# A change to a kernel

A Trainium2 kernel in raw Bass. Each change is traced through the code before it is run; then its result is given, and at the end why.

## The inputs

From the reference program:

~~~python
kernel_name = 'mk_seq_preln_d2_jaxref_r8_4c46e1'
~~~

The reference program's inputs, by name, type and shape:

~~~text
L0_attn_x: float32 [4, 1024, 128]
L0_attn_ln1_g: float32 [128]
L0_attn_ln1_b: float32 [128]
L0_attn_ln2_g: float32 [128]
L0_attn_ln2_b: float32 [128]
L0_attn_rms_in_w: float32 [128]
L0_attn_Wq: float32 [128, 128]
L0_attn_Wk: float32 [128, 128]
L0_attn_Wv: float32 [128, 256]
L0_attn_conv_q_w: float32 [128, 4]
L0_attn_conv_k_w: float32 [128, 4]
L0_attn_conv_v_w: float32 [256, 4]
L0_attn_Wa: float32 [128, 4]
L0_attn_dt_bias: float32 [4]
L0_attn_A_log: float32 [4]
L0_attn_Wb: float32 [128, 4]
L0_attn_Wg: float32 [128, 256]
L0_attn_o_norm_w: float32 [64]
L0_attn_Wo: float32 [256, 128]
L0_attn_W2: float32 [128, 128]
L0_attn_b2: float32 [128]
L0_ffn_gate_w: float32 [128, 8]
L0_ffn_exp_gate: float32 [8, 128, 176]
L0_ffn_exp_up: float32 [8, 128, 176]
L0_ffn_exp_down: float32 [8, 176, 128]
L0_ffn_sh_gate: float32 [2, 128, 176]
L0_ffn_sh_up: float32 [2, 128, 176]
L0_ffn_sh_down: float32 [2, 176, 128]
L1_attn_Wq: float32 [128, 128]
L1_attn_bq: float32 [128]
L1_attn_Wdown: float32 [128, 32]
L1_attn_bdown: float32 [32]
L1_attn_Wup: float32 [32, 256]
L1_attn_bup: float32 [256]
L1_attn_Wout: float32 [128, 128]
L1_attn_bout: float32 [128]
L1_ffn_router_w: float32 [128, 8]
L1_ffn_router_b: float32 [8]
L1_ffn_w1: float32 [8, 128, 512]
L1_ffn_b1: float32 [8, 512]
L1_ffn_w2: float32 [8, 512, 128]
L1_ffn_b2: float32 [8, 128]
L1_ffn_ow1: float32 [128, 512]
L1_ffn_ob1: float32 [512]
L1_ffn_ow2: float32 [512, 128]
L1_ffn_ob2: float32 [128]
~~~

## The kernel

This version passes the check below. Parts that the changes do not touch are left out, as marked.

~~~python
import numpy as np
import concourse.bass as bass
from concourse import mybir
from contextlib import ExitStack
F32 = mybir.dt.float32
I32 = mybir.dt.int32
U32 = mybir.dt.uint32
ALU = mybir.AluOpType
ACT = mybir.ActivationFunctionType
AX = mybir.AxisListType
B, T, D = 4, 1024, 128
P = 128
STEPS = T // P
TILES = B * STEPS
H, KD, VD, TAPS = 4, 32, 64, 4
# ... lines 16 to 23 left out
NETBANKS = 3
HEADS, HD, LATENT = 16, 8, 32
FF, CAP = 512, 160
Q = 32
# ... lines 28 to 42 left out
def delta_rule_layer(nc, x_all, const, w, x_loaded, psum):
    with ExitStack() as ctx:
        def sb(name, shape, dt=F32):
            return ctx.enter_context(nc.sbuf_tensor(name, shape, dt))
        S = named_signals(nc, ctx)
        y0 = sb("y0", [P, B, D])
        y0_solved = sb("y0_solved", [P, B, D])
        y0_kept = sb("y0_kept", [P, B, D])
# ... lines 51 to 55 left out
        stats = sb("stats", [P, B, 6])
        mean_var = sb("mean_var", [P, B, 2])
        var_eps = sb("var_eps", [P, B])
# ... lines 59 to 69 left out
        sm = sb("sm", [P, 16, B, H])
# ... lines 71 to 77 left out
        small_exp = sb("small_exp", [P, 2 * B * H + B])
        decay = sb("decay", [P, B, H, P])
# ... lines 80 to 86 left out
        PAIRS = H * B
        HALF = PAIRS // 2
        a_mat = sb("a_mat", [P, PAIRS, P])
# ... lines 90 to 99 left out
        state = sb("state_bd", [P, B, H * VD])
        update = sb("update", [P, B, H * VD])
        o_sq = sb("o_sq", [P, B, H, VD])
        o_var = sb("o_var", [P, B, H])
        o_rn = sb("o_rn", [P, B, H])
# ... lines 105 to 113 left out
        bank = psum
        BETA, NEG_BETA, G, MAG, U, RELU, DEN, SER, SQ, Q0, Q1, EB, NBG = range(13)
# ... lines 116 to 118 left out
        tile_of = lambda t, j: x_all[:, bass.ds(t * B + j, 1), :].rearrange("p a d -> p (a d)")
# ... lines 120 to 130 left out
        def norm_stats(dve, src, tag, t, stats, mean_var, var_eps):
            for j in range(B):
                last = nc.vector.bn_stats(stats[:, j, :], src(j))
            last.then_inc(S(tag + "_stats"), 1)
            wait_apart(dve, S(tag + "_stats"), t + 1)
            for j in range(B):
                last = nc.vector.bn_aggr(mean_var[:, j, :], stats[:, j, :])
            last.then_inc(S(tag + "_aggr"), 1)
            dve.wait_ge(S(tag + "_aggr"), t + 1)
            nc.vector.tensor_scalar(var_eps[:], mean_var[:, :, 1], LN_EPS, None, ALU.add).then_inc(S(tag + "_var"), 1)
        def normalise(dve, dst, src, tag, t, mean_var, rstd):
            dve.wait_ge(S(tag + "_rstd"), t + 1)
            for j in range(B):
                last = nc.vector.tensor_scalar(dst[:, j, :], src(j), mean_var[:, j, 0:1], rstd[:, j:j + 1],
                                               ALU.subtract, ALU.mult)
            last.then_inc(S(tag), 1)
        def root(pool, dst, src, n, ready, done, t):
            inverse_root(nc, pool, S, const, dst, src, n, ready, done, t)
        @block.gpsimd
        def _(pool):
            nc.gpsimd.memset(conv_in[:, :, :, 0:TAPS - 1], 0.0).then_inc(S("halo"), 1)
            nc.gpsimd.memset(state[:], 0.0).then_inc(S("state"), 1)
            nc.gpsimd.memset(a_diag[:], 0.0).then_inc(S("zeroed"), 1)
            nc.gpsimd.memset(inv[:], 0.0).then_inc(S("zeroed"), 1)
            nc.gpsimd.memset(inv_t[:], 0.0).then_inc(S("zeroed"), 1)
            pool.wait_ge(S("zeroed"), 3)
            def clear_merged():
                for q in range(0, 4, 2):
                    nc.gpsimd.memset(inv[quads[q + 1], :, quads[q]], 0.0)
                    nc.gpsimd.memset(inv_t[quads[q], :, quads[q + 1]], 0.0)
                for q in range(2):
                    ins = nc.gpsimd.memset(inv_t[quads[q], :, 2 * Q:], 0.0)
                ins.then_inc(S("cleared"), 1)
            clear_merged()
            pool.wait_ge(S("cleared"), 1)
            def body(n, m, p):
                if n is not None:
                    root(pool, rstd[:], var_eps[:], B, "ln0_var", "ln0_rstd", n)
                if m is not None:
                    pool.wait_ge(S("neg_beta_decay"), m + 1)
                    eg = small_exp[:, 0:B * H].rearrange("p (b h) -> p b h", h=H)
                    eg_end = small_exp[:, B * H:2 * B * H].rearrange("p (b h) -> p b h", h=H)
                    for dst, src, scale, tag in ((q_dec, qk[:, :, 0:H, :], eg, "q_dec"),
                                                 (k_dec, qk[:, :, H:2 * H, :], sm[:, NBG], "k_dec"),
                                                 (k_end, qk[:, :, H:2 * H, :], eg_end, "k_end")):
                        nc.gpsimd.tensor_tensor(dst[:], src, spread(scale, 3, KD), ALU.mult).then_inc(S(tag), 1)
                if n is not None:
                    root(pool, rstd[:], var_eps[:], B, "ln1_var", "ln1_rstd", n)
                if p is not None:
                    root(pool, rstd2[:], var_eps2[:], B, "ln2_var", "ln2_rstd", p)
                if n is not None:
                    pool.wait_ge(S("ln1"), n + 1)
                    nc.gpsimd.tensor_tensor(z_scaled[:], z[:], spread(const["ln1_g"][:], 1, B), ALU.mult).then_inc(S("z_scaled"), 1)
                    pool.wait_ge(S("z_scaled"), n + 1)
                    nc.gpsimd.tensor_tensor(z_affine[:], z_scaled[:], spread(const["ln1_b"][:], 1, B), ALU.add).then_inc(S("z_affine"), 1)
                    root(pool, rstd[:], var_eps[:], B, "rms_var", "rms_rstd", n)
                if p is not None:
                    nc.gpsimd.tensor_tensor(x_plus[:], x1[:], x_all[:, bass.ds(p * B, B), :], ALU.add).then_inc(S("x_plus"), 1)
                if m is not None:
                    if p is not None:
                        pool.wait_ge(S("x1"), p + 1)
                        wait_apart(pool, S("y0_solved"), m + 1)
                    else:
                        pool.wait_ge(S("y0_solved"), 1)
                    nc.gpsimd.tensor_copy(y0_kept[:], y0_solved[:]).then_inc(S("y0_kept"), 1)
                if n is not None:
                    if m is not None:
                        pool.wait_ge(S("y0_kept"), m + 1)
                    wait_apart(pool, S("ln0"), n + 1)
                    nc.gpsimd.tensor_copy(y0_solved[:], y0[:]).then_inc(S("y0_solved"), 1)
                    wait_apart(pool, S("g"), n + 1)
                    nc.gpsimd.tensor_copy(g_wide[:], spread(sm[:, G], 3, KD)).then_inc(S("g_wide"), 1)
                    if m is not None:
                        pool.wait_ge(S("att_t"), H * (m + 1))
                    for j in range(B):
                        nc.gpsimd.tensor_tensor(g_masked[:, j], spread(const["after"][:], 1, H),
                                                spread(sm[:, G, j, :], 2, P), ALU.mult).then_inc(S("g_masked"), 1)
                    wait_apart(pool, S("conv_done"), n + 1)
                    nc.gpsimd.tensor_copy(conv_in[:, :, :, 0:TAPS - 1], conv_in[:, :, :, P:P + TAPS - 1]).then_inc(S("halo"), 1)
                    root(pool, qk_rn[:].rearrange("p b n -> p (b n)"), qk_var[:].rearrange("p b n -> p (b n)"), 2 * B * H, "qk_var", "qk_rn", n)
                    for j in range(B):
                        wait_apart(pool, S("decay_raw"), B * n + j + 1)
# ... lines 213 to 223 stand in the diff
            def copy(dst, src, ready, done, t, k=1, i=0, **kw):
                act.wait_ge(S(ready), k * t + i + 1)
                nc.scalar.activation(dst, src, kw.pop("func", ACT.Copy), **kw).then_inc(S(done), 1)
            flat = lambda ap: ap.rearrange("p b n -> p (b n)")
            def blocks_of_one():
                for q in range(4):
                    ins = nc.scalar.activation(inv[quads[q], :, quads[q]], spread(const["eye"][quads[q], quads[q]], 1, PAIRS), ACT.Copy)
                ins.then_inc(S("ones"), 1)
            act.wait_ge(S("zeroed"), 3)
            blocks_of_one()
            def level(m, l):
                for a, half in enumerate(halves):
                    copy(flat(prod_diag[:, half]), bank[a][:, 0:HALF * Q], "prod_ps", "prod", m, 2 * NL, 2 * l + a)
            def body(n, m, p):
# ... lines 238 to 243 stand in the diff
                            ins = nc.scalar.activation(a_diag[quads[q], half, quads[q]], a_mat[quads[q], half, quads[q]], ACT.Copy)
                        ins.then_inc(S("a_diag"), 1)
                if p is not None:
                    for a in range(2):
                        copy(flat(o_t[:, a]), bank[6 + a][:], "o_t_ps", "o_t", p, 2, a, scale=const["o_norm_w"][:])
                if m is not None:
                    for j in range(B):
                        copy(gate[:, j, :], bank[5 - j % 2][:, 0:VALS], "gates_ps", "gate", m, B, j, func=ACT.Silu)
                    level(m, 0)
                if p is not None:
                    copy(flat(z2_t[:]), bank[7][:], "z2_t_ps", "z2_t", p, func=ACT.Identity, scale=const["ln2_g"][:], bias=const["ln2_b"][:])
                if n is not None:
                    act.wait_ge(S("z_affine"), n + 1)
                    for j in range(B):
                        last = nc.scalar.activation(z_scaled[:, j, :], z_affine[:, j, :], ACT.Square, accum_out=sum_sq[:, j:j + 1])
                    last.then_inc(S("sum_sq"), 1)
                if m is not None:
                    level(m, 1)
                if n is not None:
                    copy(flat(h_t[:]), bank[4][:], "h_t_ps", "h_t", n, scale=const["rms_in_w"][:])
                if p is not None:
                    act.wait_ge(S("pre_gelu"), p + 1)
                    nc.scalar.activation(post_gelu[:], pre_gelu[:], ACT.Gelu).then_inc(S("post_gelu"), 1)
                if n is not None:
                    act.wait_ge(S("halo"), n + 1)
                    for c in range(CHUNKS):
                        copy(conv_in[:, c, :, TAPS - 1:], bank[5 - c % 2][:].rearrange("p (b n) -> p b n", b=B), "proj_ps", "conv_in", n, CHUNKS, c)
                if m is not None:
                    level(m, 2)
                    copy(flat(qd_t[:]), bank[6][:], "decayed_ps", "decayed", m, 2, 0)
                    copy(flat(kd_t[:]), bank[7][:], "decayed_ps", "decayed", m, 2, 1)
                    for hh in range(H):
                        copy(flat(att_t[:, hh]), bank[6 + hh % 2][:], "att_t_ps", "att_t", m, H, hh)
                    level(m, 3)
                if n is not None:
                    act.wait_ge(S("decay_in_mag"), n + 1)
                    nc.scalar.activation(sm[:, U], sm[:, MAG], ACT.Exp, scale=-1.0).then_inc(S("u"), 1)
                    nc.scalar.activation(sm[:, EB], ab[:, :, H:2 * H], ACT.Exp, scale=-1.0).then_inc(S("eb"), 1)
                if m is not None:
                    for a, half in enumerate(halves):
                        copy(flat(prod[:, half]), bank[a][:], "wide_ps", "wide", m, 4, a)
                if n is not None:
                    for c in range(CHUNKS):
                        act.wait_ge(S("conv_acc"), (TAPS - 1) * CHUNKS + TAPS * CHUNKS * n + c + 1)
                        nc.scalar.activation(conv_acc[:, c], conv_acc[:, c], ACT.Silu).then_inc(S("conv_act"), 1)
                    for j in (0, 1):
                        copy(tok[:, j], bank[4 + j % 2][:], "tok_ps", "tok", n, B, j)
                if m is not None:
                    for a, half in enumerate(halves):
                        copy(flat(prod[:, half]), bank[a][:], "wide_ps", "wide", m, 4, 2 + a)
                if n is not None:
                    for j in (2, 3):
                        copy(tok[:, j], bank[4 + j % 2][:], "tok_ps", "tok", n, B, j)
                    act.wait_ge(S("tok"), B * (n + 1))
                    nc.scalar.activation(qk_sq[:], tok[:, :, 0:2 * KEYS], ACT.Square).then_inc(S("qk_sq"), 1)
                    for j in range(B):
                        copy(decay[:, j], bank[4 + j % 2][:].rearrange("p (h n) -> p h n", h=H), "decay_ps", "decay_raw", n, B, j, func=ACT.Exp)
                if m is not None:
                    for a in range(2):
                        copy(delta[:, 2 * a:2 * a + 2].rearrange("p b h n -> p (b h n)"), bank[6 + a][:], "delta_ps", "delta", m, 2, a)
# ... lines 304 to 313 stand in the diff
            def conv_tap(n, i, chunks=range(CHUNKS)):
                if n is None:
                    return
                for c in chunks:
                    tap = const["conv_w"][:, c, i:i + 1]
                    src = conv_in[:, c, :, i:i + P]
                    if i == 0:
                        dve.wait_ge(S("conv_in"), CHUNKS * n + c + 1)
                        ins = nc.vector.tensor_scalar(conv_acc[:, c], src, tap, None, ALU.mult)
                    else:
                        dve.wait_ge(S("conv_acc"), TAPS * CHUNKS * n + CHUNKS * (i - 1) + c + 1)
                        ins = nc.vector.scalar_tensor_tensor(conv_acc[:, c], src, tap, conv_acc[:, c], ALU.mult, ALU.add)
                    ins.then_inc(S("conv_acc"), 1)
            def decay_inputs(n):
                dve.wait_ge(S("ab_ps"), n + 1)
                nc.vector.tensor_tensor(ab[:], bank[5][:, 0:2 * B * H].rearrange("p (b n) -> p b n", b=B), spread(const["dt_bias"][:], 1, B), ALU.add).then_inc(S("ab"), 1)
                dve.wait_ge(S("ab"), n + 1)
                nc.vector.scalar_tensor_tensor(sm[:, MAG], ab[:, :, 0:H], -1.0, ab[:, :, 0:H], ALU.mult, ALU.max).then_inc(S("decay_in_mag"), 1)
                nc.vector.tensor_scalar(sm[:, RELU], ab[:, :, 0:H], 0.0, None, ALU.max).then_inc(S("relu"), 1)
            def decay_and_beta(n):
                step = [0]
                SMALL = 14
                def chain(ins):
                    step[0] += 1
                    ins.then_inc(S("small_step"), 1)
                    dve.wait_ge(S("small_step"), SMALL * n + step[0])
                dve.wait_ge(S("eb"), n + 1)
                chain(nc.vector.tensor_scalar(sm[:, EB], sm[:, EB], 1.0, None, ALU.add))
                chain(nc.vector.reciprocal(sm[:, BETA], sm[:, EB]))
                chain(nc.vector.tensor_scalar(sm[:, DEN], sm[:, U], 2.0, None, ALU.add))
                chain(nc.vector.reciprocal(sm[:, DEN], sm[:, DEN]))
                chain(nc.vector.tensor_tensor(sm[:, SER], sm[:, U], sm[:, DEN], ALU.mult))
                chain(nc.vector.tensor_tensor(sm[:, SQ], sm[:, SER], sm[:, SER], ALU.mult))
                chain(nc.vector.tensor_scalar(sm[:, Q0], sm[:, SQ], 1.0 / 15, None, ALU.mult))
                for k in (13, 11, 9, 7, 5, 3):
                    chain(nc.vector.scalar_tensor_tensor(sm[:, Q0], sm[:, Q0], 1.0 / k, sm[:, SQ], ALU.add, ALU.mult))
                chain(nc.vector.scalar_tensor_tensor(sm[:, Q0], sm[:, Q0], 1.0, sm[:, SER], ALU.add, ALU.mult))
                assert step[0] == SMALL
                nc.vector.scalar_tensor_tensor(sm[:, Q1], sm[:, Q0], 2.0, sm[:, RELU], ALU.mult, ALU.add).then_inc(S("softplus"), 1)
                dve.wait_ge(S("softplus"), n + 1)
                nc.vector.tensor_tensor(sm[:, Q0], sm[:, Q1], spread(const["neg_exp_a"][:], 1, B), ALU.mult).then_inc(S("g_raw"), 1)
# ... lines 355 to 360 stand in the diff
                    nc.vector.tensor_tensor(att[:, hh], bank[hh % 2][:].rearrange("p (b n) -> p b n", b=B), decay[:, :, hh, :], ALU.mult).then_inc(S("att"), 1)
            def turn_diagonal(half, k):
                for q in range(4):
                    last = nc.vector.transpose(inv[quads[q], half, quads[q]], inv_t_diag[quads[q], half, :])
                last.then_inc(S("inv"), 1)
            def level(m, l, between=lambda a: None):
                for a, half in enumerate(halves):
                    wait_apart(dve, S("merged_ps"), 2 * NL * m + 2 * l + a + 1)
                    nc.vector.copy_predicated(inv_t_diag[:, half], spread(const["merge"][:, l, :], 1, HALF),
                                              bank[2 + a][:, 0:HALF * Q].rearrange("p (m n) -> p m n", n=Q)).then_inc(S("inv_t_diag"), 1)
                    dve.wait_ge(S("inv_t_diag"), 2 * NL * m + 2 * l + a + 1)
# ... lines 372 to 377 stand in the diff
                        nc.vector.tensor_tensor(o_norm[:, 2 * a:2 * a + 2].rearrange("p b (h v) -> p (b h) v", h=H), bank[6 + a][:].rearrange("p (b v) -> p b v", v=VD),
                                                spread(o_rn[:, 2 * a:2 * a + 2].rearrange("p b h -> p (b h)"), 2, VD), ALU.mult).then_inc(S("o_norm"), 1)
# ... lines 380 to 396 stand in the diff
                    dve.wait_ge(S("ones"), m + 1)
                    wait_apart(dve, S("a_mat"), H * (m + 1))
                    for q in range(4):
                        last = nc.vector.copy_predicated(inv[quads[q], :, quads[q]], spread(const["merge_low"][quads[q], quads[q]], 1, PAIRS), a_mat[quads[q], :, quads[q]])
                    last.then_inc(S("inv_first"), 1)
                    dve.wait_ge(S("inv_first"), m + 1)
                    for q in range(4):
                        last = nc.vector.transpose(inv_t_diag[quads[q], :, :], inv[quads[q], :, quads[q]])
                    last.then_inc(S("inv_t_first"), 1)
                    mask_attention(m, (2, 3))
                if n is not None:
                    if m is not None:
                        dve.wait_ge(S("y0_solved"), m + 1)
                    normalise(dve, y0, lambda j: tile_of(n, j), "ln0", n, mean_var, rstd)
                    dve.wait_ge(S("ln0"), n + 1)
                    norm_stats(dve, lambda j: y0[:, j, :], "ln1", n, stats, mean_var, var_eps)
                if p is not None:
                    dve.wait_ge(S("y0_kept"), p + 1)
                    dve.wait_ge(S("x1_ps"), p + 1)
                    nc.vector.tensor_tensor(x1[:].rearrange("p b n -> p (b n)"), bank[6][:], y0_kept[:].rearrange("p b n -> p (b n)"), ALU.add).then_inc(S("x1"), 1)
                    wait_apart(dve, S("x1"), p + 1)
                    norm_stats(dve, lambda j: x1[:, j, :], "ln2", p, stats2, mean_var2, var_eps2)
                if n is not None:
                    normalise(dve, z, lambda j: y0[:, j, :], "ln1", n, mean_var, rstd)
                if p is not None:
                    normalise(dve, z2, lambda j: x1[:, j, :], "ln2", p, mean_var2, rstd2)
                if m is not None:
                    level(m, 0)
                if n is not None:
                    dve.wait_ge(S("sum_sq"), n + 1)
                    nc.vector.tensor_scalar(var_eps[:], sum_sq[:], 1.0 / D, RMS_EPS, ALU.mult, ALU.add).then_inc(S("rms_var"), 1)
                    dve.wait_ge(S("rms_rstd"), n + 1)
                    for j in range(B):
                        last = nc.vector.tensor_scalar(h[:, j, :], z_affine[:, j, :], rstd[:, j:j + 1], None, ALU.mult)
                    last.then_inc(S("h"), 1)
                if m is not None:
                    level(m, 1)
                if p is not None:
                    dve.wait_ge(S("w2_ps"), p + 1)
                    nc.vector.tensor_tensor(pre_gelu[:], bank[6][:].rearrange("p (b n) -> p b n", b=B), spread(const["b2"][:], 1, B), ALU.add).then_inc(S("pre_gelu"), 1)
                if m is not None:
                    level(m, 2, lambda a: conv_tap(n, 0, (2 * a, 2 * a + 1)))
                else:
                    conv_tap(n, 0)
                if n is not None:
                    decay_inputs(n)
                if m is not None:
                    def place_blocks(a):
                        for q in range(4):
                            ins = nc.vector.tensor_copy(inv_t[quads[q], halves[a], quads[q]], inv_t_diag[quads[q], halves[a], :])
                        ins.then_inc(S("inv_t32"), 1)
                        conv_tap(n, 1, (2 * a, 2 * a + 1))
                    level(m, 3, place_blocks)
                else:
                    conv_tap(n, 1)
                if p is not None:
                    dve.wait_ge(S("post_gelu"), p + 1)
                    dve.wait_ge(S("x_plus"), p + 1)
                    nc.vector.tensor_tensor(x_all[:, bass.ds(p * B, B), :], post_gelu[:], x_plus[:], ALU.add).then_inc(S("x_after_delta"), 1)
                conv_tap(n, 2)
                if n is not None:
                    conv_tap(n, 3)
                    dve.wait_ge(S("conv_acc"), TAPS * CHUNKS * (n + 1))
                    dve.sem_inc(S("conv_done"), 1)
                if m is not None:
                    for a, half in enumerate(halves):
                        wait_apart(dve, S("joined_ps"), 4 * m + a + 1)
                        joined = bank[2 + a][:].rearrange("p (m s n) -> p m s n", s=2, n=Q)
                        for s_, q in enumerate((0, 2)):
                            ins = nc.vector.tensor_copy(inv_t[quads[q], half, quads[q + 1]], joined[quads[q], :, s_, :])
                        ins.then_inc(S("inv_t64"), 1)
                        dve.wait_ge(S("inv_t64"), 2 * m + a + 1)
                        for q in (0, 2):
                            ins = nc.vector.transpose(inv[quads[q + 1], half, quads[q]], inv_t[quads[q], half, quads[q + 1]])
                        ins.then_inc(S("inv64"), 1)
                if n is not None:
                    decay_and_beta(n)
                if m is not None:
                    for a, half in enumerate(halves):
                        wait_apart(dve, S("joined_ps"), 4 * m + 2 + a + 1)
                        nc.vector.tensor_copy(inv_t[0:2 * Q, half, 2 * Q:], bank[2 + a][0:2 * Q, :].rearrange("p (m n) -> p m n", n=2 * Q)).then_inc(S("inv_t128"), 1)
                    for a in range(2):
                        dve.wait_ge(S("k_state_ps"), 2 * m + a + 1)
                        nc.vector.tensor_tensor(rhs[:, 2 * a:2 * a + 2].rearrange("p b h n -> p (b h n)"), bank[6 + a][:],
                                                beta_v[:, 2 * a:2 * a + 2].rearrange("p b h n -> p (b h n)"), ALU.add).then_inc(S("rhs"), 1)
                if n is not None:
                    dve.wait_ge(S("qk_sq"), n + 1)
                    nc.vector.tensor_reduce(qk_var[:], qk_sq[:].rearrange("p b (n k) -> p b n k", k=KD), AX.X, ALU.add).then_inc(S("qk_sum"), 1)
                    dve.wait_ge(S("qk_sum"), n + 1)
                    nc.vector.scalar_tensor_tensor(qk_var[:], qk_var[:], RMS_EPS, spread(const["q_scale"][:], 1, B), ALU.add, ALU.mult).then_inc(S("qk_var"), 1)
                    nc.vector.tensor_tensor(beta_v[:].rearrange("p b h v -> p b (h v)").rearrange("p b (h v) -> p b h v", h=H), tok[:, :, 2 * KEYS:].rearrange("p b (h v) -> p b h v", h=H),
                                            spread(sm[:, BETA], 3, VD), ALU.mult).then_inc(S("beta_v"), 1)
                    dve.wait_ge(S("qk_rn"), n + 1)
                    nc.vector.tensor_tensor(qk[:], tok[:, :, 0:2 * KEYS].rearrange("p b (n k) -> p b n k", k=KD), spread(qk_rn[:], 3, KD), ALU.mult).then_inc(S("qk"), 1)
                if m is not None:
                    for a in range(2):
                        dve.wait_ge(S("update_ps"), 2 * m + a + 1)
                        nc.vector.tensor_tensor(update[:, 2 * a:2 * a + 2], bank[6 + a][:].rearrange("p (b n) -> p b n", b=2),
                                                spread(const["own_head"][:], 1, 2), ALU.mult).then_inc(S("update"), 1)
                    dve.wait_ge(S("update"), 2 * (m + 1))
                    dve.wait_ge(S("o_ps"), 2 * (m + 1))
                    for j in range(B):
                        ins = nc.vector.scalar_tensor_tensor(state[:, j], state[:, j], small_exp[:, 2 * B * H + j:2 * B * H + j + 1], update[:, j], ALU.mult, ALU.add)
                    ins.then_inc(S("state"), 1)
                    dve.wait_ge(S("o_sq"), 2 * (m + 1))
# ... lines 502 to 511 stand in the diff
            mm, tr = nc.tensor.matmul, nc.tensor.transpose
            eye = const["eye"]
            def turn(dst, src, done):
                for j in range(B):
                    last = tr(dst[:, j * P:(j + 1) * P], src(j), eye[:])
                last.then_inc(S(done), 1)
            def keep_warm(dst, n=1):
                for _ in range(n):
                    mm(dst[:], eye[:], w["w_qkv"][:, 0:4, :].rearrange("p c n -> p (c n)"), start=True, stop=True)
            def level(m, l, between=None):
                for a, half in enumerate(halves):
                    if l == 0:
                        pe.wait_ge(S("inv_t_first"), m + 1)
                        pe.wait_ge(S("a_diag"), 2 * (m + 1))
                        pe.wait_ge(S("att"), H * (m + 1))
                    else:
                        pe.wait_ge(S("inv"), 2 * NL * m + 2 * (l - 1) + a + 1)
                    keep_warm(bank[a], 1 if l else 2)
                    for k in range(HALF):
                        last = mm(bank[a][:, k * Q:(k + 1) * Q], a_diag[:, half.start + k, :], inv_t_diag[:, half.start + k, :], start=True, stop=True)
                    last.then_inc(S("prod_ps"), 1)
                if between is not None:
                    between()
                for a, half in enumerate(halves):
                    pe.wait_ge(S("prod"), 2 * NL * m + 2 * l + a + 1)
                    keep_warm(bank[2 + a], 1 if l else 2)
                    for k in range(HALF):
                        last = mm(bank[2 + a][:, k * Q:(k + 1) * Q], inv[:, half.start + k, :], prod_diag[:, half.start + k, :], start=True, stop=True)
                    last.then_inc(S("merged_ps"), 1)
            def join(m, l):
                for a, half in enumerate(halves):
                    if l == 0:
                        pe.wait_ge(S("inv_t32"), 2 * m + a + 1)
                        pe.wait_ge(S("inv"), 2 * NL * m + 2 * (NL - 1) + a + 1)
                    else:
                        pe.wait_ge(S("inv64"), 2 * m + a + 1)
                    keep_warm(bank[a])
                    for k in range(HALF):
                        u = inv_t[:, half.start + k, :]
                        u = u.rearrange("p (s r n) -> p s r n", s=2, r=2)[:, :, 1, :] if l == 0 else u[:, 2 * Q:]
                        last = mm(bank[a][:, k * 2 * Q:(k + 1) * 2 * Q], a_mat[:, half.start + k, :], u, start=True, stop=True)
                    last.then_inc(S("wide_ps"), 1)
                for a, half in enumerate(halves):
                    pe.wait_ge(S("wide"), 4 * m + 2 * l + a + 1)
                    keep_warm(bank[2 + a])
                    for k in range(HALF):
                        last = mm(bank[2 + a][:, k * 2 * Q:(k + 1) * 2 * Q], inv[:, half.start + k, :], prod[:, half.start + k, :], start=True, stop=True)
                    last.then_inc(S("joined_ps"), 1)
            def body(n, m, p):
                def project_output():
                    pe.wait_ge(S("o_t"), 2 * (p + 1))
                    for j in range(B):
                        for a in range(2):
                            last = mm(bank[6][:, j * P:(j + 1) * P], o_t[:, a, j, :], w["w_o"][:, a, :], start=a == 0, stop=a == 1)
                    last.then_inc(S("x1_ps"), 1)
                def turn_tokens(js):
                    for j in js:
                        if j >= 2:
                            pe.wait_ge(S("tok"), B * n + j - 1)
                        for c in range(CHUNKS):
                            last = tr(bank[4 + j % 2][:, c * P:(c + 1) * P], conv_acc[:, c, j, :], eye[:])
                        last.then_inc(S("tok_ps"), 1)
                if m is not None:
                    pe.wait_ge(S("qk"), m + 1)
                    turn(bank[0], lambda j: qk[:, j, H:2 * H].rearrange("p h k -> p (h k)"), "feature_ps")
                    turn(bank[1], lambda j: qk[:, j, 0:H].rearrange("p h k -> p (h k)"), "feature_ps")
                    pe.wait_ge(S("feature"), 2 * m + 1)
                    for hh in range(H):
                        rows = slice(hh * KD, (hh + 1) * KD)
                        if hh >= 2:
                            pe.wait_ge(S("a_mat"), H * m + hh - 1)
                        for j in range(B):
                            last = mm(bank[2 + hh % 2][:, j * P:(j + 1) * P], k_t[rows, j, :], k_t[rows, j, :], start=True, stop=True, tile_position=(hh * KD, 0))
                        last.then_inc(S("kk_ps"), 1)
                    pe.wait_ge(S("feature"), 2 * (m + 1))
                    for hh in range(H):
                        rows = slice(hh * KD, (hh + 1) * KD)
                        if hh >= 2:
                            pe.wait_ge(S("att"), H * m + hh - 1)
                        for j in range(B):
                            last = mm(bank[hh % 2][:, j * P:(j + 1) * P], q_t[rows, j, :], k_t[rows, j, :], start=True, stop=True, tile_position=(hh * KD, 0))
                        last.then_inc(S("qk_ps"), 1)
                        if hh == 1:
# ... lines 595 to 598 left out
                            for j in range(B):
                                if j == 0:
                                    pe.wait_ge(S("small_exp"), m + 1)
# ... lines 602 to 650 left out
                if m is not None:
# ... lines 652 to 654 left out
                    for hh in range(H):
                        if hh >= 2:
                            pe.wait_ge(S("att_t"), H * m + hh - 1)
                        turn(bank[6 + hh % 2], lambda j: att[:, hh, j, :], "att_t_ps")
                    level(m, 3)
                    pe.wait_ge(S("state"), m + 1)
                    pe.wait_ge(S("att_t"), H * (m + 1))
                    for a in range(2):
                        for jj in range(2):
                            j = 2 * a + jj
                            last = mm(bank[6 + a][:, jj * VALS:(jj + 1) * VALS], kd_t[:, j, :], state[:, j], start=True, stop=True)
# ... lines 666 to 683 left out
                if m is not None:
                    pe.wait_ge(S("inv_t128"), 2 * (m + 1))
                    for a in range(2):
                        pe.wait_ge(S("rhs"), 2 * m + a + 1)
                        for jj in range(2):
                            for hh in range(H):
                                j = 2 * a + jj
                                c = (jj * H + hh) * VD
                                last = mm(bank[6 + a][:, c:c + VD], inv_t[:, hh * B + j, :], rhs[:, j, hh, :], start=True, stop=True)
                        last.then_inc(S("delta_ps"), 1)
                if n is not None:
                    pe.wait_ge(S("decay_raw"), B * n + 4)
                    pe.wait_ge(S("g_wide"), n + 1)
                    g_all = sm[:, G].rearrange("p b h -> p (b h)")
# ... lines 698 to 702 left out
                    last.then_inc(S("small_ps"), 1)
                if m is not None:
# ... lines 705 to 712 left out
                    for a in range(2):
                        pe.wait_ge(S("update"), 2 * m + a + 1)
                        for jj in range(2):
                            j = 2 * a + jj
                            c = jj * VALS
                            mm(bank[6 + a][:, c:c + VALS], qd_t[:, j, :], state[:, j], start=True, stop=False)
                            for hh in range(H):
                                last = mm(bank[6 + a][:, c + hh * VD:c + (hh + 1) * VD], att_t[:, hh, j, :], delta[:, j, hh, :], start=False, stop=hh == H - 1)
# ... lines 721 to 725 left out
def token_layers(nc, x_all, y_all, over_all, onehot_all, expert_all, const, w, psum):
    with ExitStack() as ctx:
        def sb(name, shape, dt=F32):
            return ctx.enter_context(nc.sbuf_tensor(name, shape, dt))
        S = named_signals(nc, ctx, "tokens_")
        bank = psum
        y = sb("m_y", [P, B, D])
        y_t = sb("m_y_t", [P, B, P])
        stats = sb("m_stats", [P, B, 6])
        mean_var = sb("m_mean_var", [P, B, 2])
        var_eps = sb("m_var_eps", [P, B])
# ... lines 737 to 779 left out
        tile_of = lambda t, j: x_all[:, bass.ds(t * B + j, 1), :].rearrange("p a d -> p (a d)")
# ... lines 781 to 793 left out
        def layernorm(dve, dst, src, tag, t):
            for j in range(B):
                last = nc.vector.bn_stats(stats[:, j, :], src(j))
            last.then_inc(S(tag + "_stats"), 1)
            wait_apart(dve, S(tag + "_stats"), t + 1)
            for j in range(B):
                last = nc.vector.bn_aggr(mean_var[:, j, :], stats[:, j, :])
            last.then_inc(S(tag + "_aggr"), 1)
            dve.wait_ge(S(tag + "_aggr"), t + 1)
            nc.vector.tensor_scalar(var_eps[:], mean_var[:, :, 1], LN_EPS, None, ALU.add).then_inc(S(tag + "_var"), 1)
            dve.wait_ge(S(tag + "_rstd"), t + 1)
            for j in range(B):
                last = nc.vector.tensor_scalar(dst[:, j, :], src(j), mean_var[:, j, 0:1], rstd[:, j:j + 1],
# ... lines 807 to 809 left out
        def _(pool):
            def body(head, nets, scores, output):
                if scores is not None:
                    t = scores
                    inverse_root(nc, pool, S, const, rstd[:], var_eps[:], B, "ln4_var", "ln4_rstd", t)
                    pool.wait_ge(S("ln4"), t + 1)
                    nc.gpsimd.tensor_tensor(x_all[:, tiles(t), :], x_all[:, tiles(t), :], spread(const["bout"][:], 1, B), ALU.add).then_inc(S("x2_bias"), 1)
                if head is not None:
                    inverse_root(nc, pool, S, const, rstd[:], var_eps[:], B, "ln3_var", "ln3_rstd", head)
# ... lines 819 to 831 left out
                for j in range(B):
# ... lines 833 to 835 left out
                    if j == 1 and output is not None:
                        inverse_root(nc, pool, S, const, rstd[:], var_eps[:], B, "ln5_var", "ln5_rstd", output)
# ... lines 838 to 845 left out
        def _(act):
# ... lines 847 to 849 left out
            def body(head, nets, scores, output):
# ... lines 851 to 875 left out
                if head is not None:
                    act.wait_ge(S("shifted"), head + 1)
                    nc.scalar.activation(exp_l[:], shifted[:], ACT.Exp).then_inc(S("exp_l"), 1)
                if scores is not None:
                    act.wait_ge(S("centred"), scores + 1)
                    nc.scalar.activation(probs[:], score[:], ACT.Exp, scale=float(HD) ** -0.5).then_inc(S("probs"), 1)
            all_steps(act, body)
        @block.vector
        def _(dve):
# ... lines 885 to 951 left out
            def third_norm(t):
# ... lines 953 to 956 left out
                layernorm(dve, y3, lambda j: tile_of(t, j), "ln5", t)
# ... lines 958 to 972 left out
            def body(head, nets, scores, output):
                if scores is not None:
                    wait_apart(dve, S("x2"), scores + 1)
                    layernorm(dve, z, lambda j: tile_of(scores, j), "ln4", scores)
                for j in range(B + 1):
                    for e in range(NETS):
                        if nets is not None and j < B:
# ... lines 980 to 983 left out
                            if e < E:
                                ins = nc.vector.scalar_tensor_tensor(out, up, weight[:, j, e:e + 1], act_gate[:, n % NETBANKS], ALU.mult, ALU.mult)
                            else:
                                ins = nc.vector.tensor_tensor(out, up, act_gate[:, n % NETBANKS], ALU.mult)
                            ins.then_inc(S("hidden"), 1)
# ... lines 989 to 1002 left out
                        if head is not None and (j, e) == (2, 1):
                            layernorm(dve, y, lambda j: tile_of(head, j), "ln3", head)
# ... lines 1005 to 1114 left out
        S = named_signals(nc, ctx, "capacity_")
        bank = psum
# ... lines 1117 to 1121 left out
        before = sb("c_before", [P, E, B, STEPS])
# ... lines 1123 to 1248 left out
def build(nc, a, out):
    with ExitStack() as ctx:
# ... lines 1251 to 1283 left out
        with nc.Block() as block:
# ... lines 1285 to 1292 left out
            def _(act):
                act.wait_ge(x_loaded, 16 * (len(loads) + STEPS))
                nc.scalar.activation(exp_a[:], const["a_log"][:], ACT.Exp).then_inc(signal("exp_a"), 1)
# ... lines 1296 to 1402 left out
~~~

## The check

Each version is built for the chip and then run in the instruction-level simulator with its race detector on. The run must end, and the outputs must be finite and agree with the reference within bounds. A version can fail by a data race, a semaphore race, a deadlock, NaN or inf, wrong values, a read of memory that it has not written, or a refusal by the build. The simulator fills memory that was never written with NaN and refuses most reads of bytes that still belong to an earlier tile.

## Change 1, to the kernel above

~~~diff
--- before.py
+++ after.py
@@ -213,11 +213,13 @@
                         nc.gpsimd.affine_select(out=decay[:, j], in_=decay[:, j], compare_op=ALU.is_ge, fill=0.0, base=0,
                                                 pattern=[[0, H], [-1, P]], channel_multiplier=1).then_inc(S("decay"), 1)
                 if m is not None:
-                    root(pool, o_rn[:].rearrange("p b n -> p (b n)"), o_var[:].rearrange("p b n -> p (b n)"), B * H, "o_var", "o_rn", m)
-                    pool.wait_ge(S("o_rn"), m + 1)
+                    pool.wait_ge(S("y0_kept"), m + 1)
+                    if n is not None:
+                        pool.wait_ge(S("decay"), B * (n + 1))
                     wait_apart(pool, S("delta_ps"), 2 * (m + 1))
                     clear_merged()
                     pool.wait_ge(S("cleared"), m + 2)
+                    root(pool, o_rn[:].rearrange("p b n -> p (b n)"), o_var[:].rearrange("p b n -> p (b n)"), B * H, "o_var", "o_rn", m)
             all_steps(pool, body)
         @block.scalar
         def _(act):
@@ -238,6 +240,8 @@
                 if m is not None:
                     copy(flat(k_t[:]), bank[0][:], "feature_ps", "feature", m, 2, 0)
                     copy(flat(q_t[:]), bank[1][:], "feature_ps", "feature", m, 2, 1)
+                    act.wait_ge(S("state"), m + 1)
+                    copy(small_exp[:], bank[4][:, 0:2 * B * H + B], "small_ps", "small_exp", m, func=ACT.Exp)
                     for a, half in enumerate(halves):
                         act.wait_ge(S("a_mat"), H * m + (a + 1) * H // 2)
                         for q in range(4):
@@ -304,10 +308,6 @@
                     blocks_of_one()
                     for a in range(2):
                         copy(o_sq[:, 2 * a:2 * a + 2].rearrange("p b h n -> p (b h n)"), bank[6 + a][:], "o_ps", "o_sq", m, 2, a, func=ACT.Square)
-                if n is not None:
-                    if m is not None:
-                        act.wait_ge(S("state"), m + 2)
-                    copy(small_exp[:], bank[4][:, 0:2 * B * H + B], "small_ps", "small_exp", n, func=ACT.Exp)
             all_steps(act, body)
         @block.vector
         def _(dve):
@@ -355,6 +355,15 @@
                 dve.wait_ge(S("g_raw"), n + 1)
                 nc.vector.tensor_scalar(sm[:, G], sm[:, Q0], LOWEST_DECAY, None, ALU.max).then_inc(S("g"), 1)
                 nc.vector.tensor_scalar(sm[:, NEG_BETA], sm[:, BETA], -1.0, None, ALU.mult).then_inc(S("neg_beta"), 1)
+            def form_a(m, heads):
+                for hh in heads:
+                    dve.wait_ge(S("kk_ps"), H * m + hh + 1)
+                    if hh == 0:
+                        dve.wait_ge(S("decay"), B * (m + 1))
+                    for j in range(B):
+                        ins = nc.vector.scalar_tensor_tensor(a_mat[:, hh * B + j, :], bank[2 + hh % 2][:, j * P:(j + 1) * P], sm[:, NEG_BETA, j, hh:hh + 1],
+                                                             decay[:, j, hh, :], ALU.mult, ALU.mult)
+                    ins.then_inc(S("a_mat"), 1)
             def mask_attention(m, heads):
                 for hh in heads:
                     dve.wait_ge(S("qk_ps"), H * m + hh + 1)
@@ -372,6 +381,10 @@
                     turn_diagonal(half, l)
                     between(a)
             def body(n, m, p):
+                if n is not None:
+                    norm_stats(dve, lambda j: tile_of(n, j), "ln0", n, stats, mean_var, var_eps)
+                if m is not None:
+                    form_a(m, (0, 1))
                 if p is not None:
                     dve.wait_ge(S("o_rn"), p + 1)
                     for a in range(2):
@@ -380,17 +393,11 @@
                     dve.wait_ge(S("gate"), B * (p + 1))
                     dve.wait_ge(S("o_norm"), 2 * (p + 1))
                     nc.vector.tensor_tensor(o_gated, o_norm[:], gate[:], ALU.mult).then_inc(S("o_gated"), 1)
-                if n is not None:
-                    norm_stats(dve, lambda j: tile_of(n, j), "ln0", n, stats, mean_var, var_eps)
-                if m is not None:
-                    for hh in range(H):
-                        dve.wait_ge(S("kk_ps"), H * m + hh + 1)
-                        if hh == 0:
-                            dve.wait_ge(S("decay"), B * (m + 1))
-                        for j in range(B):
-                            ins = nc.vector.scalar_tensor_tensor(a_mat[:, hh * B + j, :], bank[2 + hh % 2][:, j * P:(j + 1) * P], sm[:, NEG_BETA, j, hh:hh + 1],
-                                                                 decay[:, j, hh, :], ALU.mult, ALU.mult)
-                        ins.then_inc(S("a_mat"), 1)
+                if m is not None:
+                    form_a(m, (2, 3))
+                    dve.wait_ge(S("small_exp"), m + 1)
+                    dve.wait_ge(S("neg_beta"), m + 1)
+                    nc.vector.tensor_tensor(sm[:, NBG], sm[:, NEG_BETA], small_exp[:, 0:B * H].rearrange("p (b h) -> p b h", h=H), ALU.mult).then_inc(S("neg_beta_decay"), 1)
                 if m is not None:
                     mask_attention(m, (0, 1))
                     dve.wait_ge(S("cleared"), m + 1)
@@ -502,10 +509,6 @@
                     nc.vector.tensor_reduce(o_var[:], o_sq[:], AX.X, ALU.add).then_inc(S("o_sum"), 1)
                     dve.wait_ge(S("o_sum"), m + 1)
                     nc.vector.tensor_scalar(o_var[:], o_var[:], 1.0 / VD, RMS_EPS, ALU.mult, ALU.add).then_inc(S("o_var"), 1)
-                if n is not None:
-                    dve.wait_ge(S("small_exp"), n + 1)
-                    dve.wait_ge(S("neg_beta"), n + 1)
-                    nc.vector.tensor_tensor(sm[:, NBG], sm[:, NEG_BETA], small_exp[:, 0:B * H].rearrange("p (b h) -> p b h", h=H), ALU.mult).then_inc(S("neg_beta_decay"), 1)
             all_steps(dve, body)
         @block.tensor
         def _(pe):
~~~

### Trace

1. The diff, hunk by hunk.
 - Pool tail: `root(... "o_var", "o_rn", m)` moves behind `clear_merged()`. The wait on `o_rn` goes. Waits on `y0_kept` and `decay` come in. Buffers: `inv`, `inv_t`, `o_rn`, `o_var`.
 - ACT head of the `m` part: gains `act.wait_ge(S("state"), m + 1)` and the `small_exp` copy from `bank[4]`.
 - ACT tail: the same copy, keyed by `n` and guarded by `state >= m + 2`, is removed.
 - DVE: new helper `form_a` (`a_mat`, banks 2 and 3, `NEG_BETA`, `decay`).
 - DVE body head: `norm_stats` "ln0" and `form_a(m, (0, 1))` now precede the o_norm/o_gated part.
 - DVE: `form_a(m, (2, 3))` and the `NBG` product follow it, replacing the four-head loop.
 - DVE tail: the `NBG` product keyed by `n` is removed.

2. Pool counts. `y0_kept` rises once per `m` in the same body, so `m + 1` is reachable. `decay` rises B = 4 times per `n` by the preceding `affine_select`s: for n=1 the target is 8 and 8 increments exist by then. `cleared` is 1 after the prologue, 2 after m=0, so `m + 2` holds. Could `delta_ps >= 2 * (m + 1)` depend on `o_rn` of the same m? PE needs `inv_t128` and `rhs`, both from DVE before `o_var`. DVE asks for `o_rn` only as `p + 1`, one body later. No cycle.

3. Does the earlier clear hit a live reader? It writes `inv[quads[1],:,quads[0]]`, `inv[quads[3],:,quads[2]]` and blocks of `inv_t`. Their last readers are `join` and the delta matmuls `inv_t[:, hh * B + j, :]`, all on PE no later than the last `delta_ps`. The Trainium skill states that MATMULs complete in program order, so `delta_ps` covers them. DVE's transpose out of `inv_t` feeds `inv64`, which PE awaited before the second join.

4. The old clear also came after ACT's `o_sq`, through `o_var`, and hence after `blocks_of_one()`. Now the two can overlap. Do they touch the same bytes? ACT writes `inv[quads[q], :, quads[q]]`, for example partitions 32-63, columns 32-63 of each pair. Pool writes partitions 32-63, columns 0-31. They are disjoint. A detector that took interleaved strides as one span could still object. The prologue has the same pair unordered: Pool does `pool.wait_ge(S("zeroed"), 3)` then `clear_merged()`, and ACT does `act.wait_ge(S("zeroed"), 3)` then `blocks_of_one()`. That version passes, so the spans are compared exactly.

5. With the `o_rn` wait gone, `root(o_rn)` is followed directly by the next body's `root(rstd ... "ln0_var")`. Could scratch inside `inverse_root` collide? Its body is left out. In the original, `root(... "ln1_var" ...)` is followed by `root(... "ln2_var" ...)` with nothing between, and `ln2_var` does not depend on `ln1_rstd`, since DVE normalises ln1 only after the ln2 statistics. So two roots in a row are already exercised. `o_rn` itself: rewriting it for m+1 needs `o_var` for m+1, and DVE signals that after waiting for `o_rn >= p + 1` with p=m and for `o_norm`, so both the write-after-write and the read are ordered.

6. ACT `small_exp`, first trip m=0 (n=1). `state >= 1` comes from the memset; `small_ps >= 1` from PE's tail in body n=0. Middle trip m=5: `state >= 6`, that is the memset plus m=0..4, all from earlier bodies. The last m runs with n None and still executes, because the copy is now keyed by `m`. The old wait, `m + 2` with n = m + 1, is the same number.
 Can different increments satisfy the `state` wait? Pool's first increment precedes DVE's, since DVE's state update needs `update_ps` and `o_ps`, and PE passed `state >= m + 1` before those. The order is fixed.

7. Does bank 4 survive to the later read? PE in the next body writes banks 0 and 1 (feature), 2 and 3 (kk) and 0 and 1 (qk) first. At `hh == 1` comes `if j == 0: pe.wait_ge(S("small_exp"), m + 1)` ahead of the gates in banks 5 and 4. So bank 4 is held until ACT has read it. Lines 595-598 are left out; ACT's `o_t` copy reads banks 6 and 7, which suggests their target.
 Deadlock through that wait? ACT needs both feature copies, `state` from the previous body and `small_ps` from the previous body. None lies behind PE's wait.

8. Who still reads the old `small_exp` when it is overwritten? DVE's state update for m-1 is covered by `state >= m + 1`. Pool's `eg` and `eg_end` reads feed `q_dec` and `k_end`; the former reaches `o_ps` through `qd_t`, the latter feeds the state update's matmuls in the omitted lines. DVE waits `update` and `o_ps` before `state`. This chain is unchanged from the removed wait.

9. `form_a` and PE. PE's kk for hh=2 waits `a_mat >= H * m + 1`, for hh=3 `+ 2`; `form_a(m, (0, 1))` delivers both without needing o_norm. Then kk 2 and 3 exist for `form_a(m, (2, 3))`. Between them DVE waits `o_rn >= p + 1`, done by Pool at the end of its previous body, and `gate >= B * (p + 1)`, from the previous body's ACT. No wait there points at another engine's work in this body. `decay >= B * (m + 1)` is Pool's previous body.

10. The removed tail contained `dve.wait_ge(S("neg_beta"), n + 1)`, and `form_a` reads `sm[:, NEG_BETA, j, hh:hh + 1]` as a pointer scalar before the new wait. The Trainium skill warns that a same-engine read after a write on VectorE can be stale without a semaphore. Is there another wait? After `decay_and_beta(n)` DVE issues the `qk_sum` reduction and does `dve.wait_ge(S("qk_sum"), n + 1)`; the queue is strict FIFO. It later waits `qk_rn`, and `form_a` waits `kk_ps`, which depends on `qk`, a still later DVE instruction. The code already lets a signal on a loop's last instruction stand for the earlier ones. Closed by `qk_sum`.

11. `NBG`: it is written after `small_exp >= m + 1` and `neg_beta >= m + 1`, before this body's `decay_and_beta(n)` overwrites `NEG_BETA`. Pool's previous `k_dec` read of `NBG` is finished because DVE waited on `o_ps` and `update` in the previous body. Pool waits `neg_beta_decay >= m + 1` after only `root(ln0)`, which needs `ln0_var`, now the first DVE work of the body. `qk` for m was written earlier still on DVE.

12. The o_norm part moved later. Bank 6/7 data for p must survive: PE's printed writes before `hh == 1` touch banks 0-3 only. ACT's `gate` for m comes after `a_mat >= H * m + 4`, which now follows `o_gated` in DVE order, so the old gate is read first. `o_gated` is used unsliced, so it is a view of something declared in left-out lines; the owner cannot be checked, and the PE wait before turning it is also left out.

13. `norm_stats` first: `var_eps` was last read by `root(rms)`, awaited through `rms_rstd`; `x_all` tile n belongs to no write by p = n-2. Operands keep their engines and memories; no new shapes arise.

14. Weighing: every printed count matches and no cycle appears. The riskiest new access is the `NEG_BETA` read in `form_a`, closed by the `qk_sum` wait. Next is the clear against `blocks_of_one()`, closed by disjoint blocks. The residual risk is the left-out owner of `o_gated` and lines 595-598. The forecast is a pass.

Verdict before the run: it passes the check (chance of passing: 85 in 100).

### Result

The version passed the check.

## Why change 1 passed

A near version failed with a data race:

~~~text
RaceCondition: Serialization hazard (Pool instruction with Q7 core 2 writing SBUF partitions 32-47 then Pool instruction with Q7 core 0 writing SBUF partitions 32-47): the earlier instruction is Pool instruction #247 and engine Pool is only synchronized with Pool instructions through #246 when the current instruction issues; two Q7 cores both reading, or both writing, the same 16 SBUF partitions at the same time can corrupt data and hang the Pool engine (seen on trn2 hardware). Make the Pool engine wait for the earlier instruction's completion before it issues the current one.
Earlier instruction:
[cut]
~~~

From that version to this one:

~~~diff
--- before.py
+++ after.py
@@ -214,4 +214,5 @@
                                                 pattern=[[0, H], [-1, P]], channel_multiplier=1).then_inc(S("decay"), 1)
                 if m is not None:
+                    pool.wait_ge(S("y0_kept"), m + 1)
                     if n is not None:
                         pool.wait_ge(S("decay"), B * (n + 1))
~~~

The rule comes from the near version's message. When a Pool instruction writes partitions that a different Q7 core is still writing from an earlier Pool instruction, Pool must first wait for that instruction. The Trainium skill gives the background: consecutive Pool instructions are no barrier between the cores.

`clear_merged()` starts with a memset of `inv[quads[1], :, quads[0]]`, whose operand starts at partition 32, so Q7 core 0 serves 32-47. A full 128-partition instruction such as the copy into `y0_kept` uses core 2 there.

Before the change, `pool.wait_ge(S("o_rn"), m + 1)` stood between them. The change moves that root behind the clear and drops the wait. While `n` runs, the waits on `y0_kept` and on `decay >= B * (n + 1)` cover the preceding work. In a body with `n` None, all the code after the `y0_kept` copy that is guarded by `n` disappears. That copy is then the last Pool compute instruction before the clear. The `delta_ps` wait is PE's and does not show it complete.

The near version lacked exactly `pool.wait_ge(S("y0_kept"), m + 1)`. Its message has core 2 then core 0 on 32-47, synchronized only through #246. The message names no buffer, but the printed code points to the pair: with `p` present, DVE waits on `x_plus` before the work that leads to `delta_ps`, so the `delta_ps` wait synchronizes Pool through the `x_plus` add, and the next Pool compute instruction is the `y0_kept` copy, #247. After the clear, `cleared >= m + 2` protects the moved root.

On a chip. No chip run of this version is shown, and a pass in the simulator leaves that open.

The trace in hindsight. The pass rests on a point that the trace did not reach: step 2 counted the `y0_kept` and `decay` waits correctly but never asked what they protect. Steps 3 and 4 examined readers on PE and DVE and writes by ACT, not the preceding Pool instruction on other Q7 cores, and step 14 ranked the `NEG_BETA` read as riskiest. Step 5 rested on the left-out `inverse_root`; steps 7, 8 and 12 rested partly on left-out lines. The run settles for the checker the doubts over bank 4, the owner of `o_gated`, and the clear beside `blocks_of_one()`.

To carry over. When a wait between Pool instructions is moved or removed, list, for each one whose operand starts at another partition, the last Pool instruction before it in which a different Q7 core reads the same 16 SBUF partitions that it reads, or writes the same 16 that it writes, including the bodies where a stage is None, and check that Pool waits for its completion.
